# A change to a kernel

A Trainium2 kernel in raw Bass. Each change is traced through the code before it is run; then its result is given, and at the end why.

## The inputs

The reference program's inputs, by name, type and shape:

~~~text
L0_attn_x: float32 [2, 1024, 128]
L0_attn_Wq: float32 [6, 128, 128]
L0_attn_bq: float32 [6, 128]
L0_attn_Wk: float32 [6, 128, 128]
L0_attn_bk: float32 [6, 128]
L0_attn_Wv: float32 [6, 128, 128]
L0_attn_bv: float32 [6, 128]
L0_attn_Wo: float32 [6, 128, 128]
L0_attn_bo: float32 [6, 128]
L0_attn_W1: float32 [6, 128, 512]
L0_attn_b1: float32 [6, 512]
L0_attn_W2: float32 [6, 512, 128]
L0_attn_b2: float32 [6, 128]
L0_attn_ln1_g: float32 [6, 128]
L0_attn_ln1_b: float32 [6, 128]
L0_attn_ln2_g: float32 [6, 128]
L0_attn_ln2_b: float32 [6, 128]
L0_attn_lnf_g: float32 [128]
L0_attn_lnf_b: float32 [128]
L0_ffn_kernel: float32 [128, 128]
L0_ffn_bias: float32 [128]
L0_ffn_a: float32 [128, 16]
L0_ffn_b: float32 [16, 128]
~~~

## The kernel

This version passes the check below. Parts that the changes do not touch are left out, as marked.

~~~python
from contextlib import ExitStack
from itertools import groupby
import concourse.bass as bass
from concourse import mybir
F32 = mybir.dt.float32
F16 = mybir.dt.float16
BF16 = mybir.dt.bfloat16
ALU = mybir.AluOpType
ACT = mybir.ActivationFunctionType
AX_X = mybir.AxisListType.X
P = 128
# ... lines 12 to 18 stand in the diff
TB = T // P
HC = HID // P
KROWS = 101
MSCALE = 256.0
SCALE = float(HD) ** -0.5
# ... lines 24 to 26 left out
def plan_chunks():
# ... lines 28 to 30 left out
    plan, at = [], 0
# ... lines 32 to 35 left out
PLAN = plan_chunks()
CHUNKS = PLAN[-1][0] + 1
# ... lines 38 to 43 left out
def queries(ap, f, bits):
    runs = []
    for free, run in groupby([not (f >> i) & 1 for i in range(bits - 1, -1, -1)] + [True] * 5):
# ... lines 47 to 50 left out
    return v[(slice(None),) + tuple(slice(None) if free else 0 for free, _ in runs)]
def packed(ap, f, bits):
    runs = [len(list(run)) for free, run in
            groupby([not (f >> i) & 1 for i in range(bits - 1, -1, -1)] + [True] * 5) if free]
    names = "abcdefgh"[:len(runs)]
# ... lines 56 to 90 stand in the diff
        def sb(name, shape, dt=F32):
            return ctx.enter_context(nc.sbuf_tensor(name, shape, dt))
# ... lines 93 to 97 left out
        s2 = psum("s2", [P, 2, BANK])
        sums = psum("sums", [P, T])
        work = psum("work", [P, 2, BANK])
        h = sb("h", [P, TILES, D])
        x1 = sb("x1", [P, TILES, D])
        xn = sb("xn", [P, TB, D])
# ... lines 104 to 110 stand in the diff
        kst = sb("kst", [P, 2, T], F16)
        ks = sb("ks", [P, SETS, G, SETS, 32], F16)
        vb = sb("vb", [P, SETS, G, 96], BF16)
        sc = sb("sc", [P, 3, BANK], BF16)
        mrun = sb("mrun", [P, 2, T], BF16)
# ... lines 116 to 124 stand in the diff
        qkv_sb = sb("qkv_sb", [P, 2, 3, D])
        acols_sb = sb("acols_sb", [P, 2, 2])
        wo_sb = sb("wo_sb", [P, D])
        w1_sb = sb("w1_sb", [P, HID])
        w2_sb = sb("w2_sb", [P, HC, D])
        tcols_sb = sb("tcols_sb", [P, 9])
# ... lines 131 to 141 left out
        nm = sb("nm", [P, T])
# ... lines 143 to 176 left out
        q_in, k_in = (q_in0, q_in1, q_in2, q_in3), (k_in0, k_in1, k_in2, k_in3)
        class Work:
            def __init__(self, cur, tail, nxt):
                self.order = work_order(cur is not None, tail is not None, nxt is not None)
            def bank(self, key):
                return work[:, self.order.index(key) % 2, :]
            def claim(self, eng, key):
                i = self.order.index(key)
                if i >= 2:
                    eng.wait_ge(work_free[i % 2], i // 2)
            def filled(self, eng, key):
                eng.wait_ge(work_full, self.order.index(key) + 1)
            def free(self, key):
                return work_free[self.order.index(key) % 2]
# ... lines 191 to 193 left out
        def phases(eng, run):
            def end(n):
                eng.sem_inc(phase_in, 1)
                eng.wait_ge(phase_out, n)
                eng.sem_inc(phase_begun, 1)
# ... lines 199 to 202 left out
            with eng.Fori(0, L - 1) as l:
# ... lines 204 to 206 left out
                end(2 * l + 4)
            run(1, 0, None, None)
            end(2 * L + 1)
            run(None, 1, None, None)
# ... lines 211 to 216 stand in the diff
        for which in ("in", "out"):
            for b in range(B):
                pre_steps += [f"{which}{b}_{s}" for s in ("mv", "rstd", "xn")]
# ... lines 220 to 239 left out
        def value_block(j):
            a, i = divmod(j, 4)
            src = work[32 * a:32 * a + 32, :, :].rearrange("p g (t s i d) -> p (g t) s i d", t=4, s=SETS, i=4)
            def place(part):
                c = 32 * part + HD * i
                return vb[32 * i:32 * i + 32, :, :, c:c + HD].rearrange("p s (t a) d -> p t a s d", a=4)[:, :, a, :, :]
            return src[:, :, :, i, :], place
        block = ctx.enter_context(nc.Block())
        @block.sync
        def _(sp):
            for dst, src in ((fw_sb[:], fw), (fa_sb[:], fa), (fb_sb[0:16, :], fb), (ident_sb[:], ident),
# ... lines 251 to 256 left out
                sp.dma_start(dst, src).then_inc(consts_in, 16)
            sp.dma_start(h[:], x.rearrange("b (t p) d -> p (b t) d", p=P)).then_inc(x_in, 16)
            sp.dma_start(hid[:, 0, :].rearrange("p (t d) -> p t d", t=TB),
                         pos.rearrange("(t p) d -> p t d", p=P)).then_inc(x_in, 16)
            def attn_weights(b, l):
                one = bass.ds(l, 1)
                for i, src in enumerate((wq, wk, wv)):
                    sp.dma_start(qkv_sb[:, b, i, :], src[one, :, :].rearrange("a p n -> (a p) n")).then_inc(attn_w[b], 16)
# ... lines 265 to 279 stand in the diff
                if tail == 0:
                    one = bass.ds(tl, 1)
                    for dst, src in ((tcols_sb[:], tcols), (wo_sb[:], wo), (w1_sb[:], w1)):
                        sp.dma_start(dst, src[one, :, :].rearrange("a p n -> (a p) n")).then_inc(tail_w, 16)
                    sp.dma_start(rows_sb[:].rearrange("p r d -> p (r d)"),
                                 rows[one, :].rearrange("a n -> (a n)").partition_broadcast(P)).then_inc(tail_w, 16)
                    sp.dma_start(w2_sb[:], w2[one, :, :].rearrange("a (c p) n -> p (a c) n", p=P)).then_inc(tail_w, 16)
# ... lines 287 to 292 stand in the diff
                sp.sem_clear(range(S[names[0]].num, S[names[-1]].num + 1))
                sp.sem_inc(phase_out, 1)
# ... lines 295 to 311 left out
            sp.wait_ge(stored, 16 * B)
        @block.tensor
        def _(pe):
            def transposes(b, g, dst):
                for i in range(4):
                    last = pe.transpose(dst[:, i * P:(i + 1) * P], xn[:, 4 * g + i, :], ident_sb[:])
# ... lines 318 to 341 left out
                    prev(pe, f"ln{b}_t{g}")
                    transposes(b, g, work[:, g, :]).then_inc(pre, 1)
# ... lines 344 to 349 stand in the diff
                        pe.wait_ge(ht_ready, 4)
                    for i, kind in enumerate("qk"):
                        for g in range(2):
                            W.claim(pe, (kind, g))
                            pe.matmul(W.bank((kind, g)), qkv_sb[:, nxt, i, :], ht[:, nxt * T + g * BANK:][:, 0:BANK],
                                      start=True, stop=True).then_inc(work_full, 1)
                def values():
                    for g in range(2):
                        W.claim(pe, ("v", g))
                        for i in range(4):
                            mm = pe.matmul(W.bank(("v", g))[:, i * P:(i + 1) * P],
                                           ht[:, nxt * T + (4 * g + i) * P:][:, 0:P], qkv_sb[:, nxt, 2, :],
                                           start=True, stop=True)
                        mm.then_inc(work_full, 1)
                def scores(u, c, dst, nrows, ready):
                    for at, f, q0, n in in_chunk(c):
                        q = qs[0:nrows, u, :]
                        rhs = q[:, q0:q0 + n] if f == 0 else queries(q, f, 5)
                        o = dst[:, at:at + n] if f == 0 else packed(dst[:, at:at + n], f, 5)
                        mm = pe.matmul(o, ks[0:nrows, u, f, :, :].rearrange("p s j -> p (s j)"), rhs,
                                       start=True, stop=True)
# ... lines 371 to 379 stand in the diff
                def second_pass(u, c):
                    n = u * CHUNKS + c
                    if c == 0 and u:
                        pe.wait_ge(ext_done, u)
                    if n >= 2:
                        pe.wait_ge(p_ready, n - 1)
                    scores(u, c, s2[:, c % 2, :], P, s2_ready)
                def weigh(u, c):
                    n = u * CHUNKS + c
                    if c == 0 and u:
                        pe.wait_ge(pv_evac, 2 * u)
# ... lines 391 to 398 stand in the diff
                            if f == 0:
# ... lines 400 to 403 left out
                            for g in range(halves):
                                part = pr[:, g * (cnt // halves):(g + 1) * (cnt // halves)]
# ... lines 406 to 408 left out
                    mm.then_inc(pv_done, 1)
                def turn_max(u):
                    W.claim(pe, ("turn", u))
                    pe.wait_ge(max_step, (first.index(u) + 1) * NMAX)
                    o = W.bank(("turn", u)).bitcast(BF16)
                    for t in range(TB):
                        mm = pe.transpose(o[:, t * P:(t + 1) * P], mrun[:, u % 2, t * P:(t + 1) * P], ident_b[:])
                    mm.then_inc(work_full, 1)
                def extras(u):
                    pe.wait_ge(mx_ready, first.index(u) + 1)
                    W.claim(pe, ("e", u))
                    o = W.bank(("e", u))
                    for t in range(TB):
                        r = slice(96, P) if t < 4 else slice(64, 96)
                        mm = pe.matmul(o[r, (t % 4) * P:(t % 4 + 1) * P], mx[:, t, :], ident_h[:],
                                       start=True, stop=True)
                    mm.then_inc(work_full, 1)
                def max_rows():
                    for g in range(2):
                        W.claim(pe, ("em", g))
                        for i in range(4):
                            t = 4 * g + i
                            mm = pe.matmul(W.bank(("em", g))[:, i * P:(i + 1) * P],
                                           mxe[:, t, :, :, :].rearrange("p s h d -> p (s h d)"), ident_h[:],
                                           start=True, stop=True)
                        mm.then_inc(work_full, 1)
                def masked_sums():
                    pe.wait_ge(y_ready, 1)
                    for g in range(2):
                        W.claim(pe, ("c", g))
                        pe.matmul(W.bank(("c", g)), qkv_sb[:, cur, 2, :], ysub[:, g * BANK:(g + 1) * BANK],
                                  start=True, stop=True).then_inc(work_full, 1)
                def output():
# ... lines 442 to 444 left out
                    for g in range(2):
# ... lines 446 to 450 left out
                        mm.then_inc(work_full, 1)
                def turn(k):
                    pe.wait_ge(xn_ready, k)
# ... lines 454 to 468 stand in the diff
                        W.claim(pe, ("f2", g))
                        for i in range(4):
                            t = 4 * g + i
                            for c in range(HC):
                                mm = pe.matmul(W.bank(("f2", g))[:, i * P:(i + 1) * P],
# ... lines 474 to 522 stand in the diff
                half_ffn("out", b)
        @block.scalar
        def _(act):
# ... lines 526 to 531 stand in the diff
                        for g in range(2):
                            W.filled(act, (kind, g))
                            act.activation(dst[:, 0, g * BANK:(g + 1) * BANK], W.bank((kind, g)), ACT.Identity,
                                           bias=acols_sb[:, nxt, i:i + 1], scale=1.0).then_inc(hi_cast, 1)
                def copy_scores(u, c):
                    n = first.index(u) * CHUNKS + c
                    used = sum(x[-1] for x in in_chunk(c))
# ... lines 539 to 541 left out
                    else:
                        k = first.index(u) * (CHUNKS - 2) + c - 2
                        if k >= 3:
                            act.wait_ge(max_step, max_steps(k - 3))
                        dst = sc[:, k % 3, 0:used]
# ... lines 547 to 557 stand in the diff
                    r = slice(32 * u, 32 * u + 32)
                    act.copy(num[r, cur, :], sums[32:64, :]).then_inc(pv_evac, 1)
                    act.copy(den[r, cur, :], sums[64:96, :]).then_inc(pv_evac, 1)
                def extras(u):
                    W.filled(act, ("e", u))
                    n = first.index(u)
                    act.copy(qs[96:P, u, 0:BANK], W.bank(("e", u))[96:P, :])
                    act.copy(qs[96:P, u, BANK:T], W.bank(("e", u))[64:96, :]).then_inc(ext_done, 1)
                    act.wait_ge(ext_done, n + 1)
                    act.sem_inc(W.free(("e", u)), 1)
                def turned(k):
                    for g in range(2):
                        key = (f"t{k}", g)
                        W.filled(act, key)
                        act.activation(ht[:, tb * T + g * BANK:][:, 0:BANK], W.bank(key), ACT.Identity,
                                       bias=tcols_sb[:, 2 * k + 4:2 * k + 5],
# ... lines 574 to 629 stand in the diff
                        W.freed(act, ("c", g))
# ... lines 631 to 633 left out
        def _(pool):
            steps = [0]
            def done(ins):
                steps[0] += 1
                ins.then_inc(pool_step, 1)
                pool.wait_ge(pool_step, steps[0])
# ... lines 640 to 651 left out
            def run(cur, tb, nxt, nl):
# ... lines 653 to 668 stand in the diff
                        pool.wait_ge(tail_w, 80)
                        done(pool.tensor_tensor(rows_sb[:, 3, :], rows_sb[:, 3, :], rows_sb[:, 1, :], ALU.add))
                    hb = h[:, tb * TB:(tb + 1) * TB, :]
                    done(pool.tensor_tensor(hb, hb, rows_sb[:, 0:1, :].to_broadcast([P, TB, D]), ALU.add))
                    pool.sem_inc(h_ready, 1)
                def norm(k):
                    pool.wait_ge(mv_ready, k + 1)
                    rsqrt(lambda: None, rstd_ready, None)
                def affine(k):
# ... lines 678 to 681 left out
                    pool.sem_inc(h_ready, 1)
                def subset_sums(bit):
                    src = ht[:, cur * T:(cur + 1) * T] if bit == 0 else ysub[:]
# ... lines 685 to 689 left out
                def complements():
                    done(pool.tensor_copy(ylast[:], ysub[:, T - 1:T]))
                    pool.tensor_scalar(ysub[:], ysub[:], -1.0, ylast[:], ALU.mult, ALU.add).then_inc(y_ready, 1)
# ... lines 693 to 726 left out
        def _(dve):
            steps = [0]
            def done(ins):
                steps[0] += 1
                ins.then_inc(dve_step, 1)
                dve.wait_ge(dve_step, steps[0])
# ... lines 733 to 750 left out
            dve.tensor_scalar(qtmp[:, 2:3], work[:, 0, 0:1], 1.0 / 7.0, None, ALU.mult).then_inc(pre, 1)
            after(dve, "scale")
            done(dve.reciprocal(qtmp[:, 3:4], qtmp[:, 2:3]))
            dve.tensor_scalar(weff[:], fw_sb[:], qtmp[:, 3:4], None, ALU.mult).then_inc(pre, 1)
            after(dve, "q_div")
            dve.tensor_scalar(weff[:], weff[:], 12582912.0, None, ALU.add).then_inc(pre, 1)
# ... lines 757 to 760 left out
            dve.tensor_scalar(weff[:], weff[:], qtmp[:, 2:3], None, ALU.mult).then_inc(pre, 1)
# ... lines 762 to 764 left out
            dve.tensor_tensor(weff[:], work[:, 0, 0:D], weff[:], ALU.add).then_inc(pre, 1)
# ... lines 766 to 769 left out
            def turned(name, b):
                for g in range(2):
                    after(dve, f"{name}_t{g}")
                    dve.tensor_copy(ht[:, b * T + g * BANK:][:, 0:BANK], work[:, g, :]).then_inc(pre, 1)
            def half_ffn(which, b):
# ... lines 775 to 778 left out
                for g in range(2):
                    after(dve, f"{which}{b}_f{g}")
                    hg = h[:, b * TB + 4 * g:b * TB + 4 * g + 4, :].rearrange("p t d -> p (t d)")
                    dve.scalar_tensor_tensor(hg, work[:, g, :], 0.5, hg, ALU.mult, ALU.add).then_inc(pre, 1)
                after(dve, f"{which}{b}_fs1")
                dve.tensor_tensor(hb, hb, fbias_sb[:].unsqueeze(1).to_broadcast([P, TB, D]), ALU.add).then_inc(pre, 1)
# ... lines 785 to 804 left out
            dve.sem_inc(pre, 1)
            dve.sem_clear(dve_step)
            def run(cur, tb, nxt, nl):
# ... lines 808 to 813 stand in the diff
                            c = slice(g * BANK, (g + 1) * BANK)
                            dve.wait_ge(hi_cast, 2 * i + g + 1)
                            dve.scalar_tensor_tensor(dst[:, 1, c], W.bank((kind, g)), acols_sb[:, nxt, i:i + 1],
                                                     dst[:, 0, c], ALU.add, ALU.subtract).then_inc(lo_cast, 1)
                            dve.wait_ge(lo_cast, 2 * i + g + 1)
                            dve.sem_inc(W.free((kind, g)), 1)
                def spread_keys(u):
                    dve.wait_ge(k_in[u], 48)
                    for i in range(SETS):
                        ins = dve.tensor_scalar(ks[0:96, u, :, i, :],
                                                kst[0:96, u % 2, :].rearrange("p (g j) -> p g j", g=G),
                                                head_of_row[0:96, i:i + 1], None, ALU.mult)
                    ins.then_inc(stack_ready, 1)
                def running_max(u, c):
                    dve.wait_ge(s1_free, first.index(u) * CHUNKS + c + 1)
                    k = first.index(u) * (CHUNKS - 2) + c - 2
                    n = max_steps(k - 1) if k else 0
                    for at, f, q0, cnt in in_chunk(c):
# ... lines 832 to 834 left out
                        dve.tensor_tensor(m, packed(sc[:, k % 3, at:at + cnt], f, 5), m, ALU.max).then_inc(max_step, 1)
# ... lines 836 to 848 stand in the diff
                    dve.tensor_tensor(num[r, cur, :], sums[0:32, :], num[r, cur, :], ALU.add).then_inc(num_sum, 1)
                def row_max(u):
                    W.filled(dve, ("turn", u))
                    done(dve.tensor_reduce(mt[:], W.bank(("turn", u)).bitcast(BF16).rearrange("p (th j) -> p th j", j=32),
                                           AX_X, ALU.max))
                    dve.sem_inc(W.free(("turn", u)), 1)
                    v = mx[:, :, 5:9]
                    done(dve.scalar_tensor_tensor(v, mt[:].rearrange("p (t h) -> p t h", h=4), -1.0 / MSCALE,
                                                  floor_q.rearrange("p (t h) -> p t h", h=4), ALU.mult, ALU.min))
                    dve.tensor_copy(mxe[:, :, u, :, :], v.unsqueeze(3).to_broadcast([P, TB, 4, HD])).then_inc(mx_ready, 1)
# ... lines 859 to 867 stand in the diff
                        done(dve.reciprocal(den[:, tb, q], den[:, tb, q]))
                    if c == 7:
                        done(dve.tensor_tensor(num[:, tb, :], num[:, tb, :], den[:, tb, :], ALU.mult))
                    if c == 8:
                        if tb == 0:
                            dve.wait_ge(tail_w, 80)
                        dve.tensor_scalar(num[:, tb, :], num[:, tb, :], bv_col, None, ALU.add).then_inc(att_ready, 1)
                def add_stats(k):
                    dve.wait_ge(h_ready, k + 1)
                    for g in range(2):
# ... lines 878 to 880 left out
                        done(dve.tensor_tensor(hg, W.bank(key), hg, ALU.add))
                        dve.sem_inc(W.free(key), 1)
                    tile_stats(tb).then_inc(mv_ready, 1)
# ... lines 884 to 933 stand in the diff
            steps[0] = 0
            for b in range(B):
# ... lines 936 to 940 left out
                dve.tensor_tensor(hb, xn[:], lnf_sb[:, 1:2, :].to_broadcast([P, TB, D]), ALU.add).then_inc(pre, 1)
                after(dve, f"fin{b}_h")
                dve.tensor_tensor(hb, hb, x1[:, b * TB:(b + 1) * TB, :], ALU.add).then_inc(pre, 1)
# ... lines 944 to 997 left out
~~~

## The check

Each version is built for the chip and then run in the instruction-level simulator with its race detector on. The run must end, and the outputs must be finite and agree with the reference within bounds. A version can fail by a data race, a semaphore race, a deadlock, NaN or inf, wrong values, a read of memory that it has not written, or a refusal by the build. The simulator fills memory that was never written with NaN and refuses most reads of bytes that still belong to an earlier tile.

## Change 1, to the kernel above

~~~diff
--- before.py
+++ after.py
@@ -12,7 +12,8 @@
 L, B, T, D, HID, NH = 6, 2, 1024, 128, 512, 16
 HD = D // NH
 SETS = 4
-AHEAD = 2
+AHEAD = 8
+BUFS = 6
 G = 32
 BANK = 512
 TILES = B * T // P
@@ -56,35 +57,90 @@
     return ap.rearrange(f"p ({' '.join(names)}) -> p {' '.join(names)}",
                         **{k: 1 << n for k, n in zip(names, runs)})
 LAG = 2
-AT_RATIO, AT_NORM_1, AT_TURN_1 = (0, 2), (1, 2), (1, 5)
-AT_MLP_2, AT_STATS_2, AT_NORM_2, AT_TURN_2, AT_PROJECT = (2, 3), (2, 6), (2, 9), (2, 12), (3, 1)
+EVAC = 4
+FLOW = [(s, c) for s in (0, 1) for c in range(CHUNKS)]
+MLP_AT = len(FLOW)
+FLOW += [("f1", i) for i in range(2 * HC)]
+FLOW += [(s, c) for s in (2, 3) for c in range(CHUNKS)]
+END_AT = len(FLOW)
+FLOW += [("end", i) for i in range(CHUNKS + 8)]
+AT_RATIO, AT_OUTPUT, AT_STATS_1 = (0, 2), (0, 14), (1, 0)
+AT_NORM_1, AT_TURN_1 = (1, 3), (1, 6)
+AT_MLP_2, AT_STATS_2, AT_NORM_2, AT_TURN_2 = (2, 6), (2, 8), (2, 10), (2, 13)
+AT_EM, AT_MASKED, AT_PROJECT = (2, 15), (3, 1), (3, 1)
+AT_SPREAD = {2: (0, 5), 3: (1, 5), 0: (3, 6), 1: ("end", 0)}
+START_0 = (3, 8)
+VALUES_AT = 2
+TURN_LAG = 2
+ROW_LAG, EXTRA_LAG = 2, 4
 POOL_LO = (4, 9, 14)
-def ahead(u, tail):
-    return AHEAD + 2 * HC if u == 3 and tail else AHEAD
+def at(place):
+    return FLOW.index(place)
+def first_passes(cur, tail, nxt):
+    places = {}
+    if cur:
+        free = [-1] * AHEAD + [i for i in range(END_AT) if tail or FLOW[i][0] != "f1"]
+        for n, x in enumerate((u, c) for u in (1, 2, 3) for c in range(CHUNKS)):
+            places[x] = free[n]
+    if nxt:
+        start = at(START_0) if cur else END_AT
+        for c in range(CHUNKS):
+            places[0, c] = start + c
+    return places
+def products():
+    places = {}
+    for s in range(SETS):
+        for c in range(CHUNKS):
+            i = at((s, c)) + LAG
+            if s:
+                i = max(i, places[s - 1, CHUNKS - 1] + EVAC + c // 2)
+            if places:
+                i = max(i, last)
+            places[s, c] = last = i
+    return places
+def value_moves(i):
+    j = 2 * (i - END_AT - VALUES_AT)
+    return (j, j + 1) if 0 <= j < CHUNKS else ()
+def turn_place(first, u):
+    place = first[u, CHUNKS - 1] + TURN_LAG
+    return max(place, END_AT + VALUES_AT + CHUNKS // 2 + 1) if u == 0 else place
+def work_uses(cur, tail, nxt):
+    uses = [[] for _ in FLOW]
+    first = first_passes(cur, tail, nxt)
+    if tail:
+        uses[at(AT_OUTPUT)].append("o")
+        uses[at(AT_TURN_1)].append("t1")
+        for i in range(2 * HC):
+            uses[MLP_AT + i].append("f1")
+        uses[at(AT_MLP_2)].append("f2")
+        uses[at(AT_TURN_2)].append("t2")
+    for u in ([1, 2, 3] if cur else []) + ([0] if nxt else []):
+        turn = turn_place(first, u)
+        uses[turn].append(("turn", u))
+        uses[turn + EXTRA_LAG].append(("e", u))
+    if cur:
+        uses[at(AT_EM)].append("em")
+        uses[at(AT_MASKED)].append("c")
+    if nxt:
+        uses[at(AT_PROJECT)].append("q")
+        uses[at(AT_PROJECT)].append("k")
+        uses[END_AT].append("v")
+    return uses
 def by_pool(s, c):
     return s > 0 and c in POOL_LO
 def lo_count(s, c, pool):
     return sum(by_pool(i, j) == pool for i in range(s + 1) for j in range(CHUNKS) if (i, j) <= (s, c))
 def work_order(cur, tail, nxt):
-    w = []
-    for s in range(SETS):
-        if tail and s == 1:
-            w += [("t1", 0), ("t1", 1)]
-        if tail and s == 2:
-            w += [("f2", 0), ("f2", 1), ("t2", 0), ("t2", 1)]
-        if nxt and s == 3:
-            w += [("q", 0), ("q", 1), ("k", 0), ("k", 1)]
-        if cur and s < SETS - 1:
-            w += [("turn", s + 1), ("e", s + 1)]
-        if cur and s == SETS - 2:
-            w += [("em", 0), ("em", 1), ("c", 0), ("c", 1)]
-        if tail and s == 0:
-            w += [("o", 0), ("o", 1)]
-        if tail and s == 1:
-            w += [("f1", i) for i in range(2 * HC)]
-    if nxt:
-        w += [("v", 0), ("v", 1), ("turn", 0), ("e", 0)]
-    return w
+    order = []
+    for i, place in enumerate(work_uses(cur, tail, nxt)):
+        for use in place:
+            if isinstance(use, tuple):
+                order.append(use)
+            elif use == "f1":
+                order.append((use, i - MLP_AT))
+            else:
+                order += [(use, 0), (use, 1)]
+    return order
 def build(nc, x, wq, wk, wv, wo, w1, w2, acols, tcols, rows, lnf, fw, fbias, fa, fb,
           ident, masks, kextra, qextra, qrows, pos, nmask, out):
     with ExitStack() as ctx:
@@ -104,7 +160,7 @@
         ht = sb("ht", [P, B * T])
         ysub = sb("ysub", [P, T])
         ylast = sb("ylast", [P, 1])
-        csum = sb("csum", [P, B, T])
+        csum = sb("csum", [P, T])
         q_hl = sb("q_hl", [P, 2, T], F16)
         k_hl = sb("k_hl", [P, 2, T], F16)
         qs = sb("qs", [P, SETS, T], F16)
@@ -116,9 +172,9 @@
         mt = sb("mt", [P, 32])
         mx = sb("mx", [P, TB, 32], F16)
         mxe = sb("mxe", [P, TB, SETS, 4, HD], F16)
-        probs = sb("probs", [P, 4, BANK])
-        plo = sb("plo", [P, 4, BANK], BF16)
-        em = sb("em", [P, B, T])
+        probs = sb("probs", [P, BUFS, BANK])
+        plo = sb("plo", [P, BUFS, BANK], BF16)
+        em = sb("em", [P, T])
         num = sb("num", [P, B, T])
         den = sb("den", [P, B, T])
         hid = sb("hid", [P, HC, T])
@@ -211,6 +267,15 @@
             end(2 * L + 2)
         def first_units(cur, nxt):
             return ([1, 2, 3] if cur is not None else []) + ([0] if nxt is not None else [])
+        def stacks(cur, nxt):
+            return ([2, 3] if cur is not None else []) + ([0, 1] if nxt is not None else [])
+        def passes_at(cur, tb, nxt):
+            places = {i: [] for i in range(-1, len(FLOW))}
+            for x, i in first_passes(cur is not None, tb is not None, nxt is not None).items():
+                places[i].append(x)
+            return places
+        weigh_places = products()
+        weigh_at = {i: [x for x, j in weigh_places.items() if j == i] for i in range(len(FLOW))}
         NPRE = {}
         pre_steps = (["amax", "amax_t", "amax_all", "amax_b", "scale", "q_div", "q_round", "q_clip",
                       "w_int4", "fat_t", "fat", "lora", "weff"])
@@ -265,15 +330,13 @@
                 sp.dma_start(acols_sb[:, b, :], acols[one, :, :].rearrange("a p n -> (a p) n")).then_inc(attn_w[b], 16)
             def restack(u, b):
                 r = slice(32 * u, 32 * u + 32)
+                for i, part in enumerate((0, 1, 0)):
+                    sp.dma_start(kst[32 * i:32 * i + 32, u % 2, :], k_hl[r, part, :]).then_inc(k_in[u], 16)
                 for i, part in enumerate((0, 0, 1)):
                     sp.dma_start(qs[32 * i:32 * i + 32, u, :], q_hl[r, part, :]).then_inc(q_in[u], 16)
-                for i, part in enumerate((0, 1, 0)):
-                    sp.dma_start(kst[32 * i:32 * i + 32, u % 2, :], k_hl[r, part, :]).then_inc(k_in[u], 16)
             def run(cur, tail, nxt, nl, tl=None):
                 if cur is not None:
-                    restack(1, cur)
                     restack(2, cur)
-                    sp.wait_ge(stack_ready, 1)
                     restack(3, cur)
                 if nxt is not None:
                     attn_weights(nxt, nl)
@@ -287,6 +350,7 @@
                 if nxt is not None:
                     sp.wait_ge(lo_cast, 4)
                     restack(0, nxt)
+                    restack(1, nxt)
             def clear(n):
                 sp.wait_ge(phase_in, 4 * n)
                 sp.sem_inc(cleared, 1)
@@ -344,6 +408,9 @@
             def run(cur, tb, nxt, nl):
                 W = Work(cur, tb, nxt)
                 first = first_units(cur, nxt)
+                stack = stacks(cur, nxt)
+                passes = passes_at(cur, tb, nxt)
+                uses = work_uses(cur is not None, tb is not None, nxt is not None)
                 def project():
                     pe.wait_ge(attn_w[nxt], 64 * nl + 64)
                     if tb is not None:
@@ -371,9 +438,9 @@
                     mm.then_inc(ready, 1)
                 def first_pass(u, c):
                     n = first.index(u) * CHUNKS + c
-                    if c == 0:
+                    if c == 0 and u != 1:
                         pe.wait_ge(q_in[u], 48)
-                        pe.wait_ge(stack_ready, first.index(u) + 1)
+                        pe.wait_ge(stack_ready, stack.index(u) + 1)
                     if n >= 2:
                         pe.wait_ge(s1_free, n - 1)
                     scores(u, c, s1[:, c % 2, :], KROWS, s1_ready)
@@ -391,8 +458,8 @@
                         pe.wait_ge(num_sum, u)
                     pe.wait_ge(p_ready, n + 1)
                     pe.wait_ge(lo_pool if by_pool(u, c) else lo_dve, lo_count(u, c, by_pool(u, c)))
-                    high = probs[:, n % 4, :].bitcast(BF16).rearrange("p (n two) -> p n two", two=2)[:, :, 1]
-                    for k, weights in enumerate((high, plo[:, n % 4, :])):
+                    high = probs[:, n % BUFS, :].bitcast(BF16).rearrange("p (n two) -> p n two", two=2)[:, :, 1]
+                    for k, weights in enumerate((high, plo[:, n % BUFS, :])):
                         for at, f, q0, cnt in in_chunk(c):
                             pr = weights[:, at:at + cnt]
                             lhs = vb[:, u, f, :]
@@ -454,15 +521,12 @@
                     for g in range(2):
                         W.claim(pe, (f"t{k}", g))
                         transposes(tb, g, W.bank((f"t{k}", g))).then_inc(work_full, 1)
-                def mlp_1():
-                    for i in range(2 * HC):
-                        g, c = divmod(i, HC)
-                        pe.wait_ge(ht_ready, g + 1)
-                        W.claim(pe, ("f1", i))
-                        pe.matmul(W.bank(("f1", i)), w1_sb[:, c * P:(c + 1) * P],
-                                  ht[:, tb * T + g * BANK:][:, 0:BANK], start=True, stop=True).then_inc(work_full, 1)
-                        if cur is not None:
-                            first_pass(3, AHEAD + i)
+                def mlp_1(i):
+                    g, c = divmod(i, HC)
+                    pe.wait_ge(ht_ready, g + 1)
+                    W.claim(pe, ("f1", i))
+                    pe.matmul(W.bank(("f1", i)), w1_sb[:, c * P:(c + 1) * P],
+                              ht[:, tb * T + g * BANK:][:, 0:BANK], start=True, stop=True).then_inc(work_full, 1)
                 def mlp_2():
                     for g in range(2):
                         pe.wait_ge(hid_ready, HC * (g + 1))
@@ -474,49 +538,42 @@
                                                hid[:, c, t * P:(t + 1) * P], w2_sb[:, c, :],
                                                start=(c == 0), stop=(c == HC - 1))
                         mm.then_inc(work_full, 1)
-                if cur is not None:
-                    for c in range(AHEAD):
-                        first_pass(1, c)
-                for s in range(SETS):
-                    for c in range(CHUNKS):
-                        if cur is not None:
-                            second_pass(s, c)
-                            if s + 1 < SETS and c >= ahead(s + 1, tb is not None):
-                                first_pass(s + 1, c)
-                            if c >= LAG:
-                                weigh(s, c - LAG)
-                        if tb is not None:
-                            if (s, c) == AT_TURN_1:
-                                turn(1)
-                            if (s, c) == AT_MLP_2:
-                                mlp_2()
-                            if (s, c) == AT_TURN_2:
-                                turn(2)
-                        if nxt is not None and (s, c) == AT_PROJECT:
+                for u, c in passes[-1]:
+                    first_pass(u, c)
+                for i, place in enumerate(FLOW):
+                    if cur is not None and place[0] in range(SETS):
+                        second_pass(*place)
+                    for u, c in passes[i]:
+                        first_pass(u, c)
+                    if cur is not None:
+                        for u, c in weigh_at[i]:
+                            weigh(u, c)
+                    for use in uses[i]:
+                        if use in [("turn", u) for u in first]:
+                            turn_max(use[1])
+                        if use in [("e", u) for u in first]:
+                            extras(use[1])
+                        if use == "em":
+                            max_rows()
+                        if use == "c":
+                            masked_sums()
+                        if use == "o":
+                            output()
+                        if use == "t1":
+                            turn(1)
+                        if use == "f1":
+                            mlp_1(i - MLP_AT)
+                        if use == "f2":
+                            mlp_2()
+                        if use == "t2":
+                            turn(2)
+                        if use == "q":
                             project()
-                    if cur is not None:
-                        for c in range(CHUNKS - LAG, CHUNKS):
-                            weigh(s, c)
-                        if s + 1 < SETS:
-                            turn_max(s + 1)
-                            if s + 2 < SETS:
-                                for c in range(AHEAD):
-                                    first_pass(s + 2, c)
-                            extras(s + 1)
-                        if s == SETS - 2:
-                            max_rows()
-                            masked_sums()
-                    if tb is not None:
-                        if s == 0:
-                            output()
-                        if s == 1:
-                            mlp_1()
+                        if use == "v":
+                            values()
                 if nxt is not None:
-                    values()
-                    for c in range(CHUNKS):
-                        first_pass(0, c)
-                    turn_max(0)
-                    extras(0)
+                    pe.wait_ge(q_in[1], 48)
+                    pe.wait_ge(stack_ready, len(stack))
             after(pe, "consts")
             phases(pe, run)
             for b in range(B):
@@ -526,6 +583,8 @@
             def run(cur, tb, nxt, nl):
                 W = Work(cur, tb, nxt)
                 first = first_units(cur, nxt)
+                lasts = first_passes(cur is not None, tb is not None, nxt is not None)
+                e_at = {u: turn_place(lasts, u) + EXTRA_LAG for u in first}
                 def cast_hi():
                     act.wait_ge(attn_w[nxt], 64 * nl + 64)
                     for i, (kind, dst) in enumerate((("q", q_hl), ("k", k_hl))):
@@ -547,11 +606,11 @@
                     act.copy(dst, s1[:, c % 2, 0:used]).then_inc(s1_free, 1)
                 def exp_scores(u, c):
                     n = u * CHUNKS + c
-                    if n >= 4:
-                        act.wait_ge(pv_done, n - 3)
+                    if n >= BUFS:
+                        act.wait_ge(pv_done, n - BUFS + 1)
                     act.wait_ge(s2_ready, n + 1)
                     used = sum(x[-1] for x in in_chunk(c))
-                    act.activation(probs[:, n % 4, 0:used], s2[:, c % 2, 0:used], ACT.Exp,
+                    act.activation(probs[:, n % BUFS, 0:used], s2[:, c % 2, 0:used], ACT.Exp,
                                    scale=SCALE).then_inc(p_ready, 1)
                 def take_sums(u):
                     act.wait_ge(pv_done, (u + 1) * CHUNKS)
@@ -574,56 +633,60 @@
                                        scale=tcols_sb[:, 2 * k + 3:2 * k + 4]).then_inc(ht_ready, 1)
                         act.wait_ge(ht_ready, 2 * k - 1 + g)
                         act.sem_inc(W.free(key), 1)
-                def gelus():
-                    for i in range(2 * HC):
-                        g, c = divmod(i, HC)
-                        W.filled(act, ("f1", i))
-                        act.activation(hid[:, c, g * BANK:(g + 1) * BANK], W.bank(("f1", i)), ACT.Gelu,
-                                       bias=tcols_sb[:, 1 + c:2 + c], scale=1.0).then_inc(hid_ready, 1)
-                        act.wait_ge(hid_ready, i + 1)
-                        act.sem_inc(W.free(("f1", i)), 1)
+                def gelu(i):
+                    g, c = divmod(i, HC)
+                    W.filled(act, ("f1", i))
+                    act.activation(hid[:, c, g * BANK:(g + 1) * BANK], W.bank(("f1", i)), ACT.Gelu,
+                                   bias=tcols_sb[:, 1 + c:2 + c], scale=1.0).then_inc(hid_ready, 1)
+                    act.wait_ge(hid_ready, i + 1)
+                    act.sem_inc(W.free(("f1", i)), 1)
+                def masked_weights():
+                    for g in range(2):
+                        W.filled(act, ("em", g))
+                        act.activation(em[:, g * BANK:(g + 1) * BANK], W.bank(("em", g)), ACT.Exp,
+                                       scale=SCALE * MSCALE).then_inc(W.free(("em", g)), 1)
+                def masked_sums():
+                    for g in range(2):
+                        W.filled(act, ("c", g))
+                        act.copy(csum[:, g * BANK:(g + 1) * BANK], W.bank(("c", g))).then_inc(W.free(("c", g)), 1)
+                def place_values(j):
+                    if j == 0:
+                        W.filled(act, ("v", 1))
                         if cur is not None:
-                            copy_scores(3, AHEAD + i)
-                if cur is not None:
-                    for c in range(AHEAD):
-                        copy_scores(1, c)
-                for s in range(SETS):
-                    for c in range(CHUNKS):
-                        if cur is not None:
-                            exp_scores(s, c)
-                            if s + 1 < SETS and c >= ahead(s + 1, tb is not None):
-                                copy_scores(s + 1, c)
-                        if tb is not None:
-                            if (s, c) == AT_TURN_1:
-                                turned(1)
-                            if (s, c) == AT_TURN_2:
-                                turned(2)
-                        if nxt is not None and (s, c) == AT_PROJECT:
+                            act.wait_ge(pv_done, SETS * CHUNKS)
+                    src, place = value_block(j)
+                    act.copy(place(0), src).then_inc(vb_hi, 1)
+                passes = passes_at(cur, tb, nxt)
+                for u, c in passes[-1]:
+                    copy_scores(u, c)
+                for i, place in enumerate(FLOW):
+                    if cur is not None and place[0] in range(SETS):
+                        exp_scores(*place)
+                    if tb is not None and place[0] == "f1":
+                        gelu(place[1])
+                    for u, c in passes[i]:
+                        copy_scores(u, c)
+                    if cur is not None:
+                        for u in range(SETS):
+                            if i == weigh_places[u, CHUNKS - 1] + 1:
+                                take_sums(u)
+                        if place == AT_EM:
+                            masked_weights()
+                        if place == AT_MASKED:
+                            masked_sums()
+                    for u in first:
+                        if i == e_at[u] + 1:
+                            extras(u)
+                    if tb is not None:
+                        if place == AT_TURN_1:
+                            turned(1)
+                        if place == AT_TURN_2:
+                            turned(2)
+                    if nxt is not None:
+                        if place == AT_PROJECT:
                             cast_hi()
-                    if cur is not None:
-                        take_sums(s)
-                        if s + 1 < SETS:
-                            if s + 2 < SETS:
-                                for c in range(AHEAD):
-                                    copy_scores(s + 2, c)
-                            extras(s + 1)
-                        if s == SETS - 2:
-                            for g in range(2):
-                                W.filled(act, ("em", g))
-                                act.activation(em[:, cur, g * BANK:(g + 1) * BANK], W.bank(("em", g)), ACT.Exp,
-                                               scale=SCALE * MSCALE).then_inc(W.free(("em", g)), 1)
-                            for g in range(2):
-                                W.filled(act, ("c", g))
-                                act.copy(csum[:, cur, g * BANK:(g + 1) * BANK], W.bank(("c", g))).then_inc(W.free(("c", g)), 1)
-                    if tb is not None and s == 1:
-                        gelus()
-                if nxt is not None:
-                    W.filled(act, ("v", 1))
-                    for c in range(CHUNKS):
-                        copy_scores(0, c)
-                        src, place = value_block(c)
-                        act.copy(place(0), src).then_inc(vb_hi, 1)
-                    extras(0)
+                        for j in value_moves(i):
+                            place_values(j)
                 if cur is not None:
                     act.wait_ge(pv_evac, 2 * SETS)
                     for g in range(2):
@@ -653,16 +716,16 @@
                 steps[0] = 0
                 def split_weights(u, c):
                     n = u * CHUNKS + c
-                    pool.wait_ge(pv_done, n - 3)
+                    pool.wait_ge(pv_done, n - BUFS + 1)
                     pool.wait_ge(p_ready, n + 1)
                     used = sum(x[-1] for x in in_chunk(c))
-                    w = probs[:, n % 4, 0:used]
+                    w = probs[:, n % BUFS, 0:used]
                     high = w.bitcast(BF16).rearrange("p (n two) -> p n two", two=2)[:, :, 1]
-                    pool.tensor_tensor(plo[:, n % 4, 0:used], w, high, ALU.subtract).then_inc(lo_pool, 1)
+                    pool.tensor_tensor(plo[:, n % BUFS, 0:used], w, high, ALU.subtract).then_inc(lo_pool, 1)
                 def finish_attention():
-                    done(pool.tensor_scalar(em[:, tb, :], em[:, tb, :], 1.0, None, ALU.min))
+                    done(pool.tensor_scalar(em[:], em[:], 1.0, None, ALU.min))
                     pool.sem_inc(em_min, 1)
-                    done(pool.tensor_tensor(hid[:, 0, :], em[:, tb, :], nm[:], ALU.mult))
+                    done(pool.tensor_tensor(hid[:, 0, :], em[:], nm[:], ALU.mult))
                     pool.tensor_tensor(den[:, tb, :], den[:, tb, :], hid[:, 0, :], ALU.add).then_inc(den_ready, 1)
                 def residual_bias():
                     if tb == 0:
@@ -808,6 +871,9 @@
                 W = Work(cur, tb, nxt)
                 first = first_units(cur, nxt)
                 steps[0] = 0
+                passes = passes_at(cur, tb, nxt)
+                lasts = first_passes(cur is not None, tb is not None, nxt is not None)
+                row_at = {u: turn_place(lasts, u) + ROW_LAG for u in first}
                 def cast_lo():
                     for i, (kind, dst) in enumerate((("q", q_hl), ("k", k_hl))):
                         for g in range(2):
@@ -836,13 +902,13 @@
                         n += 1
                 def split_weights(u, c):
                     n = u * CHUNKS + c
-                    if n >= 4:
-                        dve.wait_ge(pv_done, n - 3)
+                    if n >= BUFS:
+                        dve.wait_ge(pv_done, n - BUFS + 1)
                     dve.wait_ge(p_ready, n + 1)
                     used = sum(x[-1] for x in in_chunk(c))
-                    w = probs[:, n % 4, 0:used]
+                    w = probs[:, n % BUFS, 0:used]
                     high = w.bitcast(BF16).rearrange("p (n two) -> p n two", two=2)[:, :, 1]
-                    dve.tensor_tensor(plo[:, n % 4, 0:used], w, high, ALU.subtract).then_inc(lo_dve, 1)
+                    dve.tensor_tensor(plo[:, n % BUFS, 0:used], w, high, ALU.subtract).then_inc(lo_dve, 1)
                 def add_sums(u):
                     dve.wait_ge(pv_evac, 2 * u + 1)
                     r = slice(32 * u, 32 * u + 32)
@@ -859,9 +925,9 @@
                 def ratio(c):
                     if c == 0:
                         dve.wait_ge(em_min, 1)
-                        done(dve.tensor_tensor(csum[:, tb, :], csum[:, tb, :], em[:, tb, ::-1], ALU.mult))
+                        done(dve.tensor_tensor(csum[:], csum[:], em[:, ::-1], ALU.mult))
                     if c == 1:
-                        done(dve.tensor_tensor(num[:, tb, :], num[:, tb, :], csum[:, tb, ::-1], ALU.add))
+                        done(dve.tensor_tensor(num[:, tb, :], num[:, tb, :], csum[:, ::-1], ALU.add))
                     if 3 <= c < 7:
                         dve.wait_ge(den_ready, 1)
                         q = slice((c - 3) * T // 4, (c - 2) * T // 4)
@@ -884,50 +950,50 @@
                 def norm(k):
                     dve.wait_ge(rstd_ready, k + 1)
                     normalize(h[:, tb * TB:(tb + 1) * TB, :]).then_inc(xn_ready, 1)
-                if cur is not None:
-                    spread_keys(1)
-                for s in range(SETS):
-                    for c in range(CHUNKS):
-                        if cur is not None:
-                            if s + 1 < SETS and c >= ahead(s + 1, tb is not None):
-                                running_max(s + 1, c)
-                            if not by_pool(s, c):
-                                split_weights(s, c)
-                            if c == CHUNKS // 2 and s + 2 < SETS:
-                                spread_keys(s + 2)
-                        if tb is not None:
-                            if s == 0:
-                                ratio(c - AT_RATIO[1])
-                            if (s, c) == AT_NORM_1:
-                                norm(0)
-                            if (s, c) == AT_STATS_2:
-                                add_stats(1)
-                            if (s, c) == AT_NORM_2:
-                                norm(1)
-                        if nxt is not None and (s, c) == AT_PROJECT:
+                def low_values(j):
+                    src, place = value_block(j)
+                    dve.wait_ge(vb_hi, 4 * (j // 4) + 4)
+                    dve.tensor_tensor(place(1), src, place(0), ALU.subtract).then_inc(vb_lo, 1)
+                    if j == CHUNKS - 1:
+                        dve.wait_ge(vb_lo, CHUNKS)
+                        for g in range(2):
+                            dve.sem_inc(W.free(("v", g)), 1)
+                for u, c in passes[-1]:
+                    if c >= 2:
+                        running_max(u, c)
+                for i, place in enumerate(FLOW):
+                    if cur is not None and place[0] in range(SETS) and not by_pool(*place):
+                        split_weights(*place)
+                    for u, c in passes[i]:
+                        if c >= 2:
+                            running_max(u, c)
+                    for u in first:
+                        if i == row_at[u]:
+                            row_max(u)
+                    if cur is not None:
+                        for u in range(SETS):
+                            if i == weigh_places[u, CHUNKS - 1] + 2:
+                                add_sums(u)
+                    for u in stacks(cur, nxt):
+                        if place == AT_SPREAD[u]:
+                            spread_keys(u)
+                    if tb is not None:
+                        if i < CHUNKS:
+                            ratio(i - at(AT_RATIO))
+                        if place == AT_STATS_1:
+                            add_stats(0)
+                        if place == AT_NORM_1:
+                            norm(0)
+                        if place == AT_STATS_2:
+                            add_stats(1)
+                        if place == AT_NORM_2:
+                            norm(1)
+                    if nxt is not None:
+                        if place == AT_PROJECT:
                             dve.wait_ge(attn_w[nxt], 64 * nl + 64)
                             cast_lo()
-                    if cur is not None:
-                        if s + 1 < SETS:
-                            row_max(s + 1)
-                        add_sums(s)
-                    if tb is not None and s == 0:
-                        add_stats(0)
-                    if tb is not None and cur is not None and s == 1:
-                        for c in range(AHEAD, ahead(3, True)):
-                            running_max(3, c)
-                if nxt is not None:
-                    spread_keys(0)
-                    for c in range(CHUNKS):
-                        if c >= AHEAD:
-                            running_max(0, c)
-                        src, place = value_block(c)
-                        dve.wait_ge(vb_hi, 4 * (c // 4) + 4)
-                        dve.tensor_tensor(place(1), src, place(0), ALU.subtract).then_inc(vb_lo, 1)
-                    dve.wait_ge(vb_lo, CHUNKS)
-                    for g in range(2):
-                        dve.sem_inc(W.free(("v", g)), 1)
-                    row_max(0)
+                        for j in value_moves(i):
+                            low_values(j)
                 if cur is not None:
                     dve.wait_ge(num_sum, SETS)
             phases(dve, run)
~~~

### Trace

1. Hunks in order.
- Constants: AHEAD 2→8, and BUFS=6.
- Plan functions: FLOW, `first_passes`, `products`, `work_uses` and `work_order` re-time the PE, ACT and DVE loops and the two `work` banks.
- `csum` and `em` lose the B axis. `probs` and `plo` go from 4 to 6 slots.
- SP: `restack(1)` moves to the previous phase (q_in[1], k_in[1], kst, qs), and `sp.wait_ge(stack_ready, 1)` goes.
- PE: stack_ready indices, slot n % BUFS, loop rewritten, tail waits added. ACT and DVE: loops rewritten. Pool: only slot count and `em` indexing change.

2. Positions. `value_block` splits j by 4 over four quadrants, which fits CHUNKS=16. FLOW is then s=0,1 at 0..31, f1 at 32..39, s=2,3 at 40..71, end at 72..95. With a tail, first passes are (1,0..7) at -1, (1,8..15) at 0..7, u=2 at 8..23, u=3 at 24..39; u=0 sits at 64..79. Without a tail u=3 takes 24..31 and 40..47. Without cur, u=0 takes 72..87. The latest "e" is 93 and its ACT copy 94, inside 95.

3. Products. (0,c) is at c+2, last 17. (1,c) is max(18+c, 21+c//2): 21,21,22,…,33. (2,c) is 42..57. (3,c) is 61,61,62,…,73. `last` is set before its first read because `places` is empty on the first trip. `at` is a loop variable only inside nested functions, so `at(AT_RATIO)` in DVE's `run` still finds the module function.

4. Can six slots stall? exp n=22 at ACT 22 waits `pv_done, n - BUFS + 1` = 17, which is weigh (1,0) at PE 21. That weigh needs pv_evac 2 (ACT 18) and num_sum 1 (DVE 19). Exp n=54 at 62 needs 49, weigh (3,0) at PE 61, which needs take_sums(2) at 58 and add_sums(2) at 59. The last take_sums is 74 and the last add_sums 75. DVE and Pool use the same n-5 guard, so slot reuse is covered for both probs and plo.

5. Work order, all three parts present: turn1 0, e1 1, o 2-3, t1 4-5, turn2 6, e2 7, f1 8-15, turn3 16, e3 17, f2 18-19, t2 20-21, em 22-23, c 24-25, q 26-27, k 28-29, v 30-31, turn0 32, e0 33. PE walks the same list, so claims and banks agree. v0 is at an even index, also without tail (16 fewer) and without cur, so `value_block`'s bank order holds.

6. Do claims cycle? At PE 14 "o" half 1 needs e1 freed by ACT 14. ACT 14 first needs s2_ready 15 and the first pass of place 14, both issued by PE before its uses. f1 i at PE 32+i needs gelu i-2 at ACT 30+i. f2 half 1 at PE 46 needs `extras(3)` at ACT 46, which follows exp n=38, already issued by PE. At 57 ACT does masked_sums before cast_hi, matching c before q; k needs q freed by DVE 57, whose split needs only ACT's exp of 57. No cycle.

7. Running maxima. turn1 at PE 9 needs max_step from DVE 7; extras at 13 needs row_max at DVE 11, whose split needs p_ready 12 (PE 11) and pv_done 6 (PE 7). ext_done 1, 2, 3 come at ACT 14, 30, 46 (54 without tail), before PE 16, 40, 56. mrun[1] is rewritten for u=3 only after s1_ready of a pass behind turn_max(1) on PE; the Trainium skill says matmuls complete in program order.

8. Does dropping `sp.wait_ge(stack_ready, 1)` expose kst? restack(3) writes kst[:, 1], last read by spread_keys(1) at the previous phase's place 72. PE ends that phase with `pe.wait_ge(stack_ready, len(stack))`, so the phase barrier covers it. restack(1, nxt) writes kst[:, 1] and qs[0:96, 1] after lo_cast 4 at DVE 57. spread_keys(3) ran at DVE 21 and PE waited for it at 24; second_pass(1) ended at PE 31 ahead of project. Closed.

9. q_in[1] and k_in[1] at the clear: PE waits `q_in[1], 48` and spread_keys(1) waits k_in[1] 48 in the phase that raises them. first_pass(1) skipping its wait in the next phase is therefore sound. ks[1] is overwritten at DVE 72, long after PE 31 and ordered through p_ready. Stack indices: u=2 needs 1 (DVE 5, PE 8), u=3 needs 2 (21, 24), u=0 needs 3 (62, 64). q_hl is rewritten at 57, after PE waited q_in[2] and q_in[3], and the spreads waited k_in.

10. Is single-copy `em` and `csum` safe? The tail reads em in Pool's finish_attention and DVE's ratio at 2..10; ACT rewrites em at 55 and csum at 57. Pool's reads precede den_ready, which ratio waits on. DVE then reaches norm(0) and xn_ready; PE's turn(1) waits on it and fills t1; ACT's turned(1) at 22 waits for that fill. Both rewrites come after. The next phase's reads follow the barrier.

11. vb: `act.wait_ge(pv_done, SETS * CHUNKS)` precedes place_values(0) at 74, after weigh (3,15) at PE 73. low_values(0) at DVE 74 waits vb_hi 4, from ACT 75. ACT 75 copies (0,11), needing the max of (0,8) from DVE 72. j=4 at DVE 76 waits ACT 77, whose copy (0,13) needs (0,10) at DVE 74, issued there before low_values. ACT finishes a quadrant before DVE reads it, so those reads do not collide. turn0 at PE 83 follows the frees at DVE 81.

12. Pool's loop is left out. It matters: weigh (2,4), split by Pool, now precedes f2 at PE 46, so a Pool norm(1) placed ahead of split (2,4) would cycle with add_stats(1) at DVE 48. The printed lines do not show that order.

13. Space: probs +4096 B, plo +2048 B, em -4096 B, csum -4096 B per partition: a net decrease. New operands keep their engines and memories.

14. No printed fault survives. The riskiest new access is restack(1, nxt) into qs and kst while a phase is live, closed by `sp.wait_ge(lo_cast, 4)` and PE's final stack_ready wait. The remaining doubt is Pool's unseen order, which would show as a deadlock. The forecast is a pass.

Verdict before the run: it passes the check (chance of passing: 75 in 100).

### Result

The version passed the check.

## Why change 1 passed

A near version failed with a semaphore race:

~~~text
SemaphoreRace: SP (I-87) clears semaphore 111:work_full from 8 to 0 but is not ordered after these increments of it, which may then land after it:
  PE (I-423) (incremented it to 8)
~~~

From that version to this one (the hunks that bear on the fault; 5 others are left out):

~~~diff
--- before.py
+++ after.py
@@ -64,12 +64,14 @@
 FLOW += [(s, c) for s in (2, 3) for c in range(CHUNKS)]
 END_AT = len(FLOW)
-FLOW += [("end", i) for i in range(22)]
-AT_RATIO, AT_OUTPUT, AT_STATS_1 = (0, 2), (0, 12), (0, 14)
-AT_NORM_1, AT_TURN_1 = (1, 2), (1, 5)
-AT_MLP_2, AT_STATS_2, AT_NORM_2, AT_TURN_2 = (2, 3), (2, 6), (2, 9), (2, 12)
-AT_MASKED, AT_PROJECT = (2, 15), (3, 1)
+FLOW += [("end", i) for i in range(CHUNKS + 8)]
+AT_RATIO, AT_OUTPUT, AT_STATS_1 = (0, 2), (0, 14), (1, 0)
+AT_NORM_1, AT_TURN_1 = (1, 3), (1, 6)
+AT_MLP_2, AT_STATS_2, AT_NORM_2, AT_TURN_2 = (2, 6), (2, 8), (2, 10), (2, 13)
+AT_EM, AT_MASKED, AT_PROJECT = (2, 15), (3, 1), (3, 1)
 AT_SPREAD = {2: (0, 5), 3: (1, 5), 0: (3, 6), 1: ("end", 0)}
 START_0 = (3, 8)
-VALUES_AT = 3
+VALUES_AT = 2
+TURN_LAG = 2
+ROW_LAG, EXTRA_LAG = 2, 4
 POOL_LO = (4, 9, 14)
 def at(place):
@@ -97,4 +99,10 @@
             places[s, c] = last = i
     return places
+def value_moves(i):
+    j = 2 * (i - END_AT - VALUES_AT)
+    return (j, j + 1) if 0 <= j < CHUNKS else ()
+def turn_place(first, u):
+    place = first[u, CHUNKS - 1] + TURN_LAG
+    return max(place, END_AT + VALUES_AT + CHUNKS // 2 + 1) if u == 0 else place
 def work_uses(cur, tail, nxt):
     uses = [[] for _ in FLOW]
@@ -108,8 +116,9 @@
         uses[at(AT_TURN_2)].append("t2")
     for u in ([1, 2, 3] if cur else []) + ([0] if nxt else []):
-        uses[first[u, CHUNKS - 1] + TURN_LAG].append(("turn", u))
-        uses[first[u, CHUNKS - 1] + EXTRA_LAG].append(("e", u))
+        turn = turn_place(first, u)
+        uses[turn].append(("turn", u))
+        uses[turn + EXTRA_LAG].append(("e", u))
     if cur:
-        uses[at(AT_MASKED)].append("em")
+        uses[at(AT_EM)].append("em")
         uses[at(AT_MASKED)].append("c")
     if nxt:
@@ -118,5 +127,4 @@
         uses[END_AT].append("v")
     return uses
-TURN_LAG, ROW_LAG, EXTRA_LAG = 2, 4, 6
 def by_pool(s, c):
     return s > 0 and c in POOL_LO
@@ -577,5 +585,5 @@
                 first = first_units(cur, nxt)
                 lasts = first_passes(cur is not None, tb is not None, nxt is not None)
-                e_at = {u: lasts[u, CHUNKS - 1] + EXTRA_LAG for u in first}
+                e_at = {u: turn_place(lasts, u) + EXTRA_LAG for u in first}
                 def cast_hi():
                     act.wait_ge(attn_w[nxt], 64 * nl + 64)
@@ -662,6 +671,8 @@
                             if i == weigh_places[u, CHUNKS - 1] + 1:
                                 take_sums(u)
-                        if i == at(AT_MASKED) + 1:
+                        if place == AT_EM:
                             masked_weights()
+                        if place == AT_MASKED:
+                            masked_sums()
                     for u in first:
                         if i == e_at[u] + 1:
~~~

The easiest place to break is the end of the phase that has only `nxt`. `work_order` gives it eight uses: q, k and v twice each, then turn 0 and e 0, so PE's e 0 raises `work_full` to 8. The only wait for 8 is `W.filled(act, ("e", u))` in ACT's `extras`, reached by `if i == e_at[u] + 1`.

Here unit 0's first passes take places 72 to 87, so turn 0 is at 89, e 0 at 93 and ACT's copy at 94. `FLOW += [("end", i) for i in range(CHUNKS + 8)]` makes the last place 95, so the copy is emitted.

The near version also put e 0 at 93 (87 plus `EXTRA_LAG` 6), but `range(22)` ended FLOW at 93. PE issued the matmuls, while ACT's `i == 94` never came. Nothing waited for 8, and SP's clear "from 8 to 0" was unordered after PE (I-423). The message names that pair; the missing `extras` follows from the code.

The deciding rule is the message's: a clear must be ordered after every earlier increment of its semaphore. PE's `eng.sem_inc(phase_in, 1)` likely gives no such order: the Trainium skill's PSUM page says a sequencer instruction waits only for dispatch of earlier ones. The near version would also leave `qs[96:P, 0, :]` unwritten by ACT for the next phase (not run).

On a chip. No chip run of this version is shown, and a pass in the simulator leaves that open.

The trace in hindsight. The forecast was right. Step 2 decided it: "The latest "e" is 93 and its ACT copy 94, inside 95" is the margin the near version lacked, though step 14 named `restack(1, nxt)` as the riskiest access instead.

Step 6 is false in "f1 i at PE 32+i needs gelu i-2 at ACT 30+i" for i of 0 and 1. With all parts present these are uses 8 and 9, and they need turn 2 and e 2 freed, by DVE 27 and ACT 30; the statement holds from i of 2. Its no-cycle conclusion stands.

Step 12 rested on Pool's left-out loop; the result settles that its order made no deadlock in the simulator.

To carry over. When an unrolled schedule is moved onto a list of places with lags, check for the phase whose passes start latest that every `i == place + lag` consumer still falls inside the list; one beyond its end is silently dropped, and its semaphore wait with it.
